# A change to a kernel

A Trainium2 kernel in raw Bass. Each change is traced through the code before it is run; then its result is given, and at the end why.

## The inputs

From the reference program:

~~~python
kernel_name = 'mk_gnn_ffn_d1_gnn_r16_0338d9'
~~~

The reference program's inputs, by name, type and shape:

~~~text
x: float32 [625, 768]
src: int32 [20000]
dst: int32 [20000]
L0_gnn_W1: float32 [768, 1024]
L0_gnn_a_src1: float32 [4, 256]
L0_gnn_a_dst1: float32 [4, 256]
L0_gnn_b1: float32 [1024]
L0_gnn_g1: float32 [1024]
L0_gnn_be1: float32 [1024]
L0_gnn_Wr1: float32 [768, 1024]
L0_gnn_br1: float32 [1024]
L0_gnn_W2: float32 [1024, 768]
L0_gnn_a_src2: float32 [1, 768]
L0_gnn_a_dst2: float32 [1, 768]
L0_gnn_b2: float32 [768]
L0_gnn_g2: float32 [768]
L0_gnn_be2: float32 [768]
L0_gnn_Wr2: float32 [1024, 768]
L0_gnn_br2: float32 [768]
L0_ffn_ln1_g: float32 [768]
L0_ffn_ln1_b: float32 [768]
L0_ffn_ln2_g: float32 [768]
L0_ffn_ln2_b: float32 [768]
L0_ffn_Wq: float32 [12, 768, 64]
L0_ffn_Wk: float32 [12, 768, 64]
L0_ffn_Wv: float32 [12, 768, 64]
L0_ffn_Wp: float32 [768, 768]
L0_ffn_bp: float32 [768]
L0_ffn_Wg: float32 [768, 8]
L0_ffn_W1: float32 [8, 768, 3072]
L0_ffn_b1: float32 [8, 3072]
L0_ffn_W2: float32 [8, 3072, 768]
L0_ffn_b2: float32 [8, 768]
~~~

## The kernel

This version passes the check below. Parts that the changes do not touch are left out, as marked.

~~~python
from contextlib import ExitStack
import concourse.bass as bass
from concourse import mybir
F32, F16, I32, U32 = mybir.dt.float32, mybir.dt.float16, mybir.dt.int32, mybir.dt.uint32
ACT = mybir.ActivationFunctionType
ALU = mybir.AluOpType
AX_X = mybir.AxisListType.X
BIG = 1e30
BANK = 512
SLOT = 2 * BANK
SLOTS = 4
def item_plan(T, HEADS, FH, FC):
    plan = [(("edges",), "D"), (("bounds",), "D")]
# ... lines 14 to 49 left out
    for t in range(T + 3):
        if t < T:
            plan.append((("proj", t), "D"))
        if 2 <= t < T + 2:
# ... lines 54 to 61 stand in the diff
                   W1, b1, W2, b2, out):
    N, D = x.shape
    NE = src.shape[0]
    P = 125
    T = N // P
    HEADS, HID = g_as1.shape
    HC = HEADS * HID
    FH, _, HS = Wq.shape
    E, _, DF = W1.shape
    KD, KH = D // 128, HC // 128
    FC = FH * HS // 128
# ... lines 73 to 77 left out
    C, CW = 6, DF // 6
    CK = CW // 128
    assert CW == BANK and C % 2 == 0
    BR = 128
    NB = T + E - 1
    assert BR * T >= N
    plan = item_plan(T, HEADS, FH, FC)
    item = {name: n for n, (name, _) in enumerate(plan)}
# ... lines 86 to 95 stand in the diff
        SW = 6144
        area = ctx.enter_context(nc.sbuf_tensor("area", [128, 6 * SW], F32))
        TW, XW, CWD = KH * (N + 1), T * D, T * N
        low = ctx.enter_context(nc.sbuf_tensor("low", [128, TW + 2 * XW + CWD], F32))
        psum = ctx.enter_context(nc.psum_tensor("psum", [128, SLOTS * SLOT], F32))
        def A(slot, at, n, parts=128):
            return area[0:parts, slot * SW + at:slot * SW + at + n]
        def v3(ap, a):
            return ap.rearrange("p (a b) -> p a b", a=a)
        T_ = low[:, 0:TW]
        X_ = low[0:P, TW:TW + XW]
        S_ = low[0:P, TW + XW:TW + 2 * XW]
# ... lines 108 to 111 left out
        total = v3(S_, T)
# ... lines 113 to 126 left out
        zero16 = A(2, 3869, BANK // 2).bitcast(F16)
# ... lines 128 to 157 left out
        ROWS = 5
        abuf = [low[0:P, TW + 2 * XW + i * N:TW + 2 * XW + (i + 1) * N] for i in range(ROWS)]
        attT = [[v3(A(4, at + part * T * 64, T * 64, P).bitcast(F16), T) for part in range(2)]
# ... lines 161 to 167 stand in the diff
        w1_s = [[v3(A(c, q * W1W, W1W).bitcast(F16), KD) for q in range(2)] for c in range(C)]
        w2_s = [[v3(A(c, 2 * W1W + q * W2W, W2W).bitcast(F16), CK) for q in range(2)] for c in range(C)]
        RING = 6
        raw = [low[:, at + q * W1W:at + (q + 1) * W1W] for at in (TW, TW + 2 * XW, TW + XW) for q in range(2)]
        assert W1W == W2W and 2 * W1W + D <= XW and 2 * W1W <= CWD
        y_o = low[:, TW + 2 * W1W:TW + 2 * W1W + D]
        xt = T_[:, 0:D]
# ... lines 175 to 185 left out
        U = len(UNITS)
# ... lines 187 to 194 left out
        smalls = ctx.enter_context(nc.sbuf_tensor("smalls", [128, 528], F32))
        carved = [0]
        def small(parts, *shape, dt=F32):
            n = 1
            for k in shape:
                n *= k
            v = smalls[0:parts, carved[0]:carved[0] + n]
            carved[0] += n
            assert carved[0] <= 528
            if dt is not F32:
                v = v.bitcast(dt)
            return v3(v, shape[0]) if len(shape) == 2 else v
        ident, ones = small(128, 128), small(128, 128)
        stats, mv = small(P, T, 12), small(P, T, 2)
        rstd, half = small(P, T), small(P, T)
        a_src, a_dst = small(P, T, HEADS), small(P, T, HEADS)
        big = small(P, 1)
# ... lines 212 to 228 stand in the diff
            v = A(2, at2[0], n, parts)
            at2[0] += n
            assert at2[0] <= SW
            return v3(v, shape[0]) if len(shape) == 2 else v
        lg, sel, cum = scratch(P, T, E), scratch(P, T, E), scratch(P, T + 1, E)
        tmx, pos_f = scratch(P, T), scratch(P, T)
        iota8, desc8, zero8 = scratch(P, E), scratch(P, E), scratch(P, E)
        nblk, nblk_sum, start, active, active_sum, order, base8, junk8 = (scratch(P, E) for _ in range(8))
        block_no, match, prod, tab_f = scratch(1, NB), scratch(1, NB, E), scratch(1, NB, E), scratch(1, 4, NB)
# ... lines 238 to 245 stand in the diff
        edges_in, rows1_in, rows2_in = sem("edges_in"), sem("rows1_in"), sem("rows2_in")
        arows1_in, arows2_in, x2_in, small_in = sem("arows1_in"), sem("arows2_in"), sem("x2_in"), sem("small_in")
        w1g_in, wr1g_in, w2g_in, wr2g_in = sem("w1g_in"), sem("wr1g_in"), sem("w2g_in"), sem("wr2g_in")
        wq_in, wk_in, wv_in, wp_in, late_in = sem("wq_in"), sem("wk_in"), sem("wv_in"), sem("wp_in"), sem("late_in")
# ... lines 250 to 252 left out
        step = sem("step")
# ... lines 254 to 262 left out
        ln_done = {n: sem(f"ln_{n}") for n in ("x0", "n1", "n2")}
        row_ok, pair_ok, neg_ok, exp_ok, prob_ok = (sem(n) for n in ("row_ok", "pair_ok", "neg_ok", "exp_ok", "prob_ok"))
        epi_a, epi_b, epi_c = sem("epi_a"), sem("epi_b"), sem("epi_c")
        summed = sem("summed")
        b2_high, b1_high, b1_ok = sem("b2_high"), sem("b1_high"), sem("b1_ok")
        zeroed = sem("zeroed")
        weights_split = sem("weights_split")
        g_high, g_low = sem("g_high"), sem("g_low")
        w_high, w_low = sem("w_high"), sem("w_low")
# ... lines 272 to 278 stand in the diff
        turned_ok = sem("turned_ok")
        xt_in, xt_used, xtT, ht_ok = sem("xt_in"), sem("xt_used"), sem("xtT"), sem("ht_ok")
# ... lines 281 to 288 stand in the diff
            return psum[0:parts, s * SLOT:s * SLOT + n]
        def free(pe, name):
            if item[name] >= SLOTS:
                who, n = emptied[item[name] - SLOTS]
                pe.wait_ge(act_emptied if who == "A" else dve_emptied, n)
        def done(eng, name):
            eng.wait_ge(made, item[name] + 1)
        def was_emptied(eng, name):
            who, n = emptied[item[name]]
            eng.wait_ge(act_emptied if who == "A" else dve_emptied, n)
        def tview(name, k, n, parts=128):
            return v3(place(name, k * 128, parts), k)[:, :, 0:n]
        def bcast(row, parts):
            return bass.AP(tensor=row.tensor, offset=row.offset, ap=[[0, parts], [1, row.shape[0]]])
        def spread(ap, shape, keep):
            steps = [[0, shape[1]], [0, shape[2]]]
# ... lines 305 to 311 stand in the diff
            wait_split(eng, a, unit_of[w, c, 1])
        HALVES = (slice(0, 64), slice(64, 128))
        AHEAD, PER_STEP = 3, U // (C + 2)
        assert U % (C + 2) == 0
        def slice_(convert, a, b, k):
            for u in range(k * PER_STEP, (k + 1) * PER_STEP):
# ... lines 318 to 325 stand in the diff
                a = eng.value_load(tab[0:1, 1, bass.ds(b, 1)], min_val=0, max_val=E - 1)
                is_first = eng.value_load(tab[0:1, 2, bass.ds(b, 1)], min_val=0, max_val=1)
                new_next = eng.value_load(tab[0:1, 3, bass.ds(b, 1)], min_val=0, max_val=1)
                SPLIT = C + 2 - AHEAD
                with eng.If(is_first > 0):
                    for s_ in range(SPLIT):
                        block_steps(b, e, s_)
                        slice_(convert, a, b, s_ + AHEAD)
                with eng.Else():
                    for s_ in range(SPLIT):
                        block_steps(b, e, s_)
                with eng.If(new_next > 0):
                    for s_ in range(SPLIT, C + 2):
                        block_steps(b, e, s_)
                        slice_(convert, a + 1, b + 1, s_ - SPLIT)
                with eng.Else():
                    for s_ in range(SPLIT, C + 2):
                        block_steps(b, e, s_)
                block_end(b)
        block = ctx.enter_context(nc.Block())
        @block.sync
        def _(sp):
            sp.dma_start(edge_i[:, 0, :], src.rearrange("(g n) -> g n", g=G)).then_inc(edges_in, 16)
            sp.dma_start(edge_i[:, 1, :], dst.rearrange("(g n) -> g n", g=G)).then_inc(edges_in, 16)
            for t in range(T):
                for r0, r1 in ((0, 112), (112, P)):
                    sp.dma_start(tok[r0:r1, t, :], x[t * P + r0:t * P + r1, :]).then_inc(x_in[t], 16)
            sp.dma_start(w1_g, g_W1.rearrange("(k p) n -> p k n", p=128)).then_inc(w1g_in, 16)
            sp.dma_start(wr1_g, g_Wr1.rearrange("(k p) n -> p k n", p=128)).then_inc(wr1g_in, 16)
            for r, a in zip(row_a, (g_as1, g_ad1)):
                sp.dma_start(r, bcast(a.rearrange("h c -> (h c)"), P)).then_inc(arows1_in, 16)
            for n, a in (("br1", g_br1), ("b1", g_b1), ("g1", g_g1), ("be1", g_be1)):
                sp.dma_start(row1[n], bcast(a, P)).then_inc(rows1_in, 16)
# ... lines 359 to 361 left out
            sp.dma_start(wg_s[:, :, :], Wg.rearrange("(k p) e -> p k e", p=128)).then_inc(small_in, 16)
            done(sp, ("count", T - 1))
            sp.dma_start(v3(staged, KH), g_W2.rearrange("(k p) n -> p k n", p=128)).then_inc(w2g_in, 16)
            sp.wait_ge(g_low, 1)
            sp.dma_start(v3(staged, KH), g_Wr2.rearrange("(k p) n -> p k n", p=128)).then_inc(wr2g_in, 16)
            sp.wait_ge(epi_c, T)
            for n, a in (("br2", g_br2), ("b2", g_b2), ("g2", g_g2), ("be2", g_be2)):
                sp.dma_start(row2[n], bcast(a, P)).then_inc(rows2_in, 16)
            for r, a in zip(row_a2, (g_as2, g_ad2)):
                sp.dma_start(r, bcast(a.rearrange("h c -> (h c)"), P)).then_inc(arows2_in, 16)
# ... lines 372 to 375 left out
            sp.wait_ge(g_low, 2)
            load_heads(staged[:, 0:KD * D], Wv, wv_in)
            done(sp, ("agg", 2, T - 1))
            for t in range(T):
                sp.dma_start(total[:, t, :], x[t * P:(t + 1) * P, :]).then_inc(x2_in, 16)
            sp.wait_ge(w_low, 1)
            load_heads(staged[:, 0:KD * D], Wq, wq_in)
            sp.wait_ge(epi_b, 2 * T)
            load_heads(wk_staged, Wk, wk_in)
            done(sp, ("KT", FC - 1))
            for q, half_ in enumerate(wp_staged):
# ... lines 387 to 399 stand in the diff
                is_first = sp.value_load(tab[0:1, 2, bass.ds(b, 1)], min_val=0, max_val=1)
# ... lines 401 to 407 stand in the diff
                            wait_split(sp, a, u - RING + U, -1)
                        if w == 1:
                            half_chunk = W1[bass.ds(e, 1), q * D // 2:(q + 1) * D // 2, c * CW:(c + 1) * CW]
# ... lines 411 to 415 left out
        def _(pool):
            n = [0]
            def link(ins):
                n[0] += 1
                ins.then_inc(pstep, 1)
                pool.wait_ge(pstep, n[0])
            link(pool.memset(ones, 0.0))
            link(pool.affine_select(out=ident, in_=ones, compare_op=ALU.not_equal, fill=1.0, base=0,
                                    pattern=[[-1, 128]], channel_multiplier=1))
# ... lines 425 to 428 left out
            link(pool.iota(iota16[:, 0:N], pattern=[[1, N]], base=0, channel_multiplier=0,
                           allow_small_or_imprecise_dtypes=True))
            link(pool.iota(first_node, pattern=[[P, T]], base=0, channel_multiplier=0,
                           allow_small_or_imprecise_dtypes=True))
            link(pool.iota(g_i[:, 0:1], pattern=[[1, 1]], base=1, channel_multiplier=1,
                           allow_small_or_imprecise_dtypes=True))
            pool.iota(g_i[:, 1:2], pattern=[[1, 1]], base=G, channel_multiplier=-1,
                      allow_small_or_imprecise_dtypes=True).then_inc(consts, 1)
            norms = [0]
            def inverse_root(t0, t1):
                norms[0] += 1
                pool.wait_ge(var_ok, norms[0])
                link(pool.tensor_scalar(rstd[:, t0:t1], mv[:, t0:t1, 1], EPS, None, ALU.add))
# ... lines 442 to 458 stand in the diff
                link(pool.tensor_copy(high_low[0], whole))
                pool.tensor_tensor(high_low[1], whole, high_low[0], ALU.subtract).then_inc(weights_split, 1)
            inverse_root(0, T)
            pool.wait_ge(rows1_in, 64)
            for t in range(T):
                pool.wait_ge(epi_a, t + 1)
                link(pool.tensor_tensor(agg1[:, t, :], agg1[:, t, :], row1["g1"], ALU.mult))
                pool.tensor_tensor(agg1[:, t, :], agg1[:, t, :], row1["be1"], ALU.add).then_inc(epi_b, 1)
# ... lines 467 to 469 left out
            for t in range(T + 1):
                if t < T:
                    pool.wait_ge(epi_a, T + t + 1)
                    link(pool.tensor_tensor(agg2[:, t, :], agg2[:, t, :], row2["g2"], ALU.mult))
                    pool.tensor_tensor(agg2[:, t, :], agg2[:, t, :], row2["be2"], ALU.add).then_inc(epi_b, 1)
# ... lines 475 to 480 left out
            pool.memset(q_places[-1], 0.0).then_inc(zeroed, 1)
            pool.wait_ge(w_low, 3)
            link(pool.memset(causal, 0.0))
            link(pool.affine_select(out=causal[:, N - P:N], in_=causal[:, N - P:N], compare_op=ALU.is_ge, fill=-BIG,
                                    base=0, pattern=[[-1, P]], channel_multiplier=1))
            pool.wait_ge(hT_low, T)
            link(pool.memset(ones16, 1.0))
            link(pool.memset(before, 1.0))
# ... lines 489 to 494 stand in the diff
                      allow_small_or_imprecise_dtypes=True).then_inc(consts, 1)
            done(pool, ("QT", FC - 1))
            pool.memset(A(4, 0, 2 * T * 128, P), 0.0).then_inc(zeroed, 1)
# ... lines 498 to 536 stand in the diff
            last = [-1]
            def emptied_by(name, ins):
                assert plan[item[name]][1] == "A" and item[name] > last[0]
                last[0] = item[name]
                ins.then_inc(act_emptied, 1)
# ... lines 542 to 551 left out
            for d in range(T):
# ... lines 553 to 556 left out
                act.sem_inc(distance_ok[d], 1)
                act.sem_inc(src_act_ready[d], 1)
                with act.Fori(0, groups) as i:
                    act.wait_ge(src_act_ready[d], i + 1)
                    act.activation(distance[:, 0:N], iota16[:, 0:N], ACT.Abs, scale=-1.0,
                                   bias=eT[:, 0, J - 1, bass.ds(lo + i, 1)]).then_inc(distance_ok[d], 1)
                    act.wait_ge(distance_ok[d], i + 2)
                    act.sem_inc(act_turn, 1)
# ... lines 565 to 574 left out
            def graph_high(loaded, high_low):
                act.wait_ge(loaded, 16)
                act.activation(high_low[0], staged, ACT.Copy, scale=SCALE_UP).then_inc(g_high, 1)
            for layer, heads in ((1, HEADS), (2, 1)):
                if layer == 2:
                    graph_high(w2g_in, w2_parts)
                    for t in range(T):
# ... lines 582 to 585 left out
                        act.activation(h1T[0][:, :, t * P:(t + 1) * P], tview(("h1T", t), KH, P), ACT.Copy).then_inc(h1_high, 1)
# ... lines 587 to 625 left out
            for t in range(T):
# ... lines 627 to 637 left out
                act.activation(hT[0][:, :, t * P:(t + 1) * P], raw_, ACT.Copy).then_inc(hT_high, 1)
# ... lines 639 to 641 left out
            act.wait_ge(zeroed, 1)
# ... lines 643 to 650 left out
            for c in range(FC):
                done(act, ("KT", c))
                act.activation(KT[0][:, c, 0:N], place(("KT", c), N), ACT.Copy, scale=1.0 / SCALE_UP).then_inc(part_high, 1)
            n = T * FH
            act.wait_ge(zeroed, 2)
            for i in range(n + 3):
                if 2 <= i < n + 2:
# ... lines 658 to 661 left out
                    act.activation(attT[i % 2][0][:, 0:k, 0:P], tview(("attT", i - 2), k, P, P),
                                   ACT.Copy).then_inc(part_high, 1)
# ... lines 664 to 671 left out
            for t in range(T):
                done(act, ("OT", t))
                act.activation(OT[0][:, :, t * P:(t + 1) * P], tview(("OT", t), KD, P), ACT.Copy).then_inc(OT_high, 1)
# ... lines 675 to 681 stand in the diff
                    ins = act.activation(h2T[:, k, t * P:(t + 1) * P], tview(("h2T", t), KD, P)[:, k, :],
                                         ACT.Identity, scale=cols[:, 2, k:k + 1], bias=cols[:, 3, k:k + 1])
                emptied_by(("h2T", t), ins)
                if t >= 1:
                    copy(("gate", t - 1), lg[:, t - 1, :], place(("gate", t - 1), E, P))
            copy(("gate", T - 1), lg[:, T - 1, :], place(("gate", T - 1), E, P))
            act.wait_ge(routed, 1)
            act.sem_inc(hid_cp, 2)
# ... lines 690 to 698 stand in the diff
            def tokens_high(b):
                act.wait_ge(turned_ok, b + 1)
                act.wait_ge(hid_mm, b * C + C)
                act.activation(ht[0], turned, ACT.Copy).then_inc(hthi_ok, 1)
            def block_steps(b, e, s_):
                if s_ < C:
                    act.wait_ge(hid_mm, b * C + (C + s_ + 1))
# ... lines 706 to 717 stand in the diff
                    act.wait_ge(hid_used, b * C + (C + c - 1))
                    act.activation(hidT[c % 2][0], v3(psum[:, (2 + c % 2) * BANK:(3 + c % 2) * BANK], CK),
                                   ACT.Copy).then_inc(hidhi_ok, 1)
# ... lines 721 to 738 stand in the diff
            def link(ins):
                n[0] += 1
                ins.then_inc(step, 1)
                dve.wait_ge(step, n[0])
            last = [-1]
            def emptied_by(name, ins):
                assert plan[item[name]][1] == "D" and item[name] > last[0]
                last[0] = item[name]
                ins.then_inc(dve_emptied, 1)
# ... lines 748 to 773 left out
            dve.sem_inc(bounds_v, 1)
            done(dve, ("edges",))
            dve.tensor_reduce(vm, place(("edges",))[0:2 * T, BANK:BANK + G], AX_X, ALU.max).then_inc(bounds_v, 1)
# ... lines 777 to 810 left out
            for d in range(T):
# ... lines 812 to 815 left out
                with dve.Fori(0, groups) as i:
                    dve.wait_ge(oh_used[d], i + 1)
                    dve.sem_inc(dve_turn, 1)
# ... lines 819 to 831 left out
                dve.tensor_tensor(diag, diag, ident[0:P, 0:P], ALU.add).then_inc(counted, 1)
# ... lines 833 to 840 left out
            def graph_attention(layer, heads, width, agg, bias_row):
                n_, before_ = heads * T, 0 if layer == 1 else HEADS * T
                source_diagonals(layer, 0)
                for i in range(n_ + 3):
# ... lines 845 to 863 left out
                    if i >= 3:
                        dve.wait_ge(inverted, g - 2)
                        h, t = divmod(i - 3, T)
                        q = slice((g - 3) % 4, (g - 3) % 4 + 1)
                        done(dve, ("agg", layer, i - 3))
                        emptied_by(("agg", layer, i - 3), dve.scalar_tensor_tensor(
# ... lines 870 to 876 stand in the diff
            variance(agg1, HC)
            for t in range(T):
                normal(agg1[:, t, :], agg1[:, t, :], t).then_inc(epi_a, 1)
            def graph_low(n, high_low):
                dve.wait_ge(g_high, n)
                dve.scalar_tensor_tensor(out=high_low[1], in0=staged, scalar=SCALE_UP, in1=high_low[0], op0=ALU.mult,
                                         op1=ALU.subtract).then_inc(g_low, 1)
            graph_low(1, w2_parts)
            for t in range(T):
# ... lines 886 to 889 left out
                dve.scalar_tensor_tensor(out=res1[:, t, :], in0=agg1[:, t, :], scalar=0.0, in1=res1[:, t, :],
                                         op0=ALU.max, op1=ALU.add).then_inc(epi_c, 1)
# ... lines 892 to 906 left out
            def weights_low(n, whole, high_low):
                dve.wait_ge(w_high, n)
                dve.scalar_tensor_tensor(out=high_low[1], in0=whole, scalar=SCALE_UP, in1=high_low[0], op0=ALU.mult,
                                         op1=ALU.subtract).then_inc(w_low, 1)
            def hT_lows(t):
                dve.wait_ge(hT_high, t + 1)
                columns = slice(t * P, (t + 1) * P)
                dve.tensor_tensor(hT[1][:, :, columns], v3(hT_raw[t % 2], KD), hT[0][:, :, columns],
                                  ALU.subtract).then_inc(hT_low, 1)
# ... lines 916 to 944 left out
            for c in range(FC):
# ... lines 946 to 948 left out
                for q, rows in enumerate(HALVES):
                    hi_, lo_ = QT[2 * c + q]
                    ins = dve.scalar_tensor_tensor(
# ... lines 952 to 960 left out
            dve.wait_ge(zeroed, 2)
# ... lines 962 to 990 left out
            for t in range(T):
                columns = slice(t * P, (t + 1) * P)
                dve.wait_ge(OT_high, t + 1)
# ... lines 994 to 1000 stand in the diff
            dve.wait_ge(late_in, LATE)
            for t in range(T):
                done(dve, ("proj", t))
                emptied_by(("proj", t), dve.scalar_tensor_tensor(
                    out=tok[:, t, :], in0=place(("proj", t), D, P), scalar=1.0 / SCALE_UP, in1=tok[:, t, :],
                    op0=ALU.mult, op1=ALU.add))
                was_emptied(dve, ("proj", t))
                link(dve.tensor_tensor(tok[:, t, :], tok[:, t, :], bp_row, ALU.add))
                variance(tok, D, t, t + 1)
# ... lines 1010 to 1017 stand in the diff
            link(dve.tensor_reduce(tmx, sel, AX_X, ALU.max))
            dve.tensor_tensor(sel16, sel, by_token(tmx), ALU.is_equal).then_inc(sel_ok, 1)
            dve.tensor_tensor(sel, sel, by_token(tmx), ALU.is_equal).then_inc(sel_ok, 1)
            done(dve, ("rank",))
            emptied_by(("rank",), dve.tensor_copy(cum, v3(place(("rank",), (T + 1) * E, P), T + 1)))
# ... lines 1023 to 1032 left out
            link(dve.tensor_tensor(order, active_sum, active, ALU.subtract))
            link(dve.tensor_scalar(base8, start, float(BR), None, ALU.mult))
            for t in range(T):
# ... lines 1036 to 1047 stand in the diff
            link(dve.tensor_tensor(prod, over(block_no, 1), over(start, 2), ALU.is_equal))
            link(dve.tensor_tensor(prod, prod, match, ALU.mult))
            link(dve.tensor_reduce(tab_f[:, 2, :], prod, AX_X, ALU.add))
            link(dve.tensor_copy(tab_f[:, 3, NB - 1:NB], zero8[0:1, 0:1]))
# ... lines 1052 to 1063 stand in the diff
                high_, low_ = unit_parts(u)
                dve.wait_ge(high_ok, a * U + (u + 1))
                dve.tensor_tensor(low_, raw_view(u), high_, ALU.subtract).then_inc(low_ok, 1)
# ... lines 1067 to 1072 left out
            def tokens_low(b):
                dve.wait_ge(hthi_ok, b + 1)
                dve.tensor_tensor(ht[1], turned, ht[0], ALU.subtract).then_inc(ht_ok, 1)
            def first_tokens(b):
                turn_in(b)
                tokens_low(b)
            def block_steps(b, e, s_):
                if s_ == 3:
                    turn_in(b + 1)
                if 1 <= s_ <= C:
                    c = s_ - 1
                    dve.wait_ge(hidhi_ok, b * C + (c + 1))
                    dve.tensor_tensor(hidT[c % 2][1], v3(psum[:, (2 + c % 2) * BANK:(3 + c % 2) * BANK], CK),
                                      hidT[c % 2][0], ALU.subtract).then_inc(hid_relu, 1)
                    if c == C - 1:
# ... lines 1088 to 1094 stand in the diff
            expert_blocks(dve, low_part, first_tokens, block_steps, block_end)
        @block.tensor
        def _(pe):
# ... lines 1098 to 1105 left out
            def product(name, k, left, right, width, parts):
                free(pe, name)
                at = 0
                while at < width:
                    w = min(BANK, width - at)
                    for q in range(k):
                        ins = pe.matmul(place(name)[0:parts, at:at + w], left(q), right(q)[:, at:at + w],
                                        start=(q == 0), stop=(q == k - 1))
                    at += w
                ins.then_inc(made, 1)
# ... lines 1116 to 1121 left out
            pe.transpose(out_e[0:2 * T, BANK:BANK + G], v_b, ident[0:G, 0:G]).then_inc(made, 1)
            pe.wait_ge(bounds_v, 2)
            pe.transpose(place(("bounds",))[0:1, 0:2 * T], vm, ident[0:2 * T, 0:2 * T]).then_inc(made, 1)
            for t in range(T):
                pe.wait_ge(ln_done["x0"], t + 1)
# ... lines 1127 to 1129 left out
            for d in range(T):
                pe.sem_inc(oh_used[d], AHEAD_G)
# ... lines 1132 to 1237 left out
            for t in range(T + 3):
# ... lines 1239 to 1241 left out
                if 2 <= t < T + 2:
                    pe.wait_ge(ln_done["n2"], t - 1)
# ... lines 1244 to 1247 left out
            pe.wait_ge(sel_ok, 1)
            free(pe, ("rank",))
            for t in range(T + 1):
                for q in range(min(t + 1, T)):
                    ins = pe.matmul(place(("rank",))[0:P, t * E:(t + 1) * E],
# ... lines 1253 to 1267 stand in the diff
            pe.sem_inc(hid_mm, C)
            pe.sem_inc(hid_used, C)
            def turn_tokens(b):
                pe.wait_ge(xt_in, b * 16 + 16)
                for k in range(KD):
                    ins = pe.transpose(psum[:, 6 * BANK + k * BR:6 * BANK + (k + 1) * BR],
# ... lines 1274 to 1280 stand in the diff
                def first_product(c):
                    if c == 0:
                        pe.wait_ge(ht_ok, b + 1)
                    wait_chunk(pe, a, 1, c)
                    pe.wait_ge(hid_cp, b * C + (c + 1))
# ... lines 1286 to 1293 left out
                def turn_hidden(c):
                    pe.wait_ge(hid_cp, b * C + (c + 3))
                    pe.wait_ge(hid_relu, b * C + (c + 1))
# ... lines 1297 to 1299 left out
                    ins.then_inc(hid_tr, 1)
                def second_product(c):
                    wait_chunk(pe, a, 2, c)
# ... lines 1303 to 1315 stand in the diff
                    if s_ < C:
                        first_product(s_)
                    if 1 <= s_ <= C:
# ... lines 1319 to 1347 left out
~~~

## The check

Each version is built for the chip and then run in the instruction-level simulator with its race detector on. The run must end, and the outputs must be finite and agree with the reference within bounds. A version can fail by a data race, a semaphore race, a deadlock, NaN or inf, wrong values, a read of memory that it has not written, or a refusal by the build. The simulator fills memory that was never written with NaN and refuses most reads of bytes that still belong to an earlier tile. The race detector takes semaphore waits and drains, with what follows from them, as order. Queue order serves between TensorE's matmuls and transposes, except in the row-tile case below; on another engine it does not order a compute instruction's write after an earlier compute instruction's read, whatever the distance. It also counts as data races, when nothing orders them, two engines on one PSUM bank and 32-partition quadrant, reads included; two matmuls from different row tiles of one tiling mode into one bank and quadrant; and two Pool instructions in which different Q7 cores both read or both write the same 16 partitions, the cores being counted from each operand's start partition. A wait on an engine's compute instruction covers its earlier compute instructions. Most reads of SBUF or PSUM bytes last written under another tensor's name are refused, padding included.

## Change 1, to the kernel above

~~~diff
--- before.py
+++ after.py
@@ -54,8 +54,7 @@
             plan.append((("h2T", t - 2), "A"))
         if t >= 3:
             plan.append((("gate", t - 3), "A"))
-    plan += [(("rank",), "D"), (("selT",), "D")]
-    plan += [(("b2sum", t), "D") for t in range(T)]
+    plan += [(("rank",), "D"), (("ids",), "D")]
     return plan
 def gnn_moe_kernel(nc, x, src, dst, g_W1, g_as1, g_ad1, g_b1, g_g1, g_be1, g_Wr1, g_br1, g_W2, g_as2, g_ad2,
                    g_b2, g_g2, g_be2, g_Wr2, g_br2, ln1_g, ln1_b, ln2_g, ln2_b, Wq, Wk, Wv, Wp, bp, Wg,
@@ -86,10 +85,10 @@
     emptied = []
     for n, (_, who) in enumerate(plan):
         emptied.append((who, sum(w == who for _, w in plan[:n + 1])))
-    hs_dram = nc.dram_tensor("sorted_tokens", [(NB + 2) * BR, D], F32, kind="Internal").ap()
-    ts_dram = nc.dram_tensor("sorted_totals", [(NB + 2) * BR, D], F32, kind="Internal").ap()
-    is_dram = nc.dram_tensor("sorted_ids", [(NB + 2) * BR, 1], I32, kind="Internal").ap()
-    NOWHERE = 1 << 20
+    n2_dram = nc.dram_tensor("token_rows", [N, D], F32, kind="Internal").ap()
+    total_dram = nc.dram_tensor("total_rows", [N, D], F32, kind="Internal").ap()
+    NOWHERE = 2048
+    assert N < NOWHERE
     with ExitStack() as ctx:
         def sem(name):
             return ctx.enter_context(nc.semaphore(name))
@@ -161,7 +160,7 @@
                 for at in (0, T * 128)]
         n2 = v3(A(5, 0, T * D, P), T)
         h2T = v3(A(4, 0, KD * N), KD)
-        b2_s = A(2, 4096, D, E)
+        b2_rows = A(2, 4096, D, 64 + E)
         b1_rows = A(3, 2 * KW + N + D + P + QW + 1, CW, 112)
         assert 2 * KW + N + D + P + QW + 1 + CW <= SW and E * C == 48
         W1W, W2W = KD * CW // 2, CK * D // 2
@@ -212,17 +211,14 @@
         negm, rsum, rinv = small(P, 4), small(P, 4), small(P, 4)
         cols = small(128, 4, KD)
         wg_s = small(128, KD, E)
-        pos_i = small(P, T, dt=U32)
-        token_id = small(P, T, dt=I32)
-        ids = small(128, 1, dt=U32)
+        token_id = small(P, T)
         tab = small(1, 4, NB, dt=I32)
         nblocks = small(1, 1, dt=I32)
         at3 = 4096 + 2 * N + 4 * J * G
         g_i, mm_s, v_b = A(3, at3, 2, G), A(3, at3 + 2, 2, G), A(3, at3 + 4, 2 * T, G)
         first_node, touches = A(3, at3 + 14, T, G), A(3, at3 + 19, T, G)
         vm, rr, ri = A(3, at3 + 24, 1, 2 * T), A(3, at3 + 25, 2 * T, 1), A(3, at3 + 35, 2 * T, 1).bitcast(I32)
-        nowhere = A(3, at3 + 45, NB + 2).bitcast(I32)
-        assert at3 + 45 + NB + 2 <= SW
+        assert at3 + 45 <= SW
         at2 = [5120]
         def scratch(parts, *shape):
             n = shape[0] * (shape[1] if len(shape) == 2 else 1)
@@ -238,8 +234,16 @@
         before = A(3, 2 * KW + N + D, PP // 2, P).bitcast(F16)[:, 0:P]
         ones16 = scratch(P, PP // 2).bitcast(F16)[:, 0:P]
         sel16 = v3(scratch(P, T * E // 2).bitcast(F16), T)
-        selT = A(2, 0, T * 64).bitcast(F16)
-        b2_parts = [A(2, T * 64 + q * D // 2, D // 2).bitcast(F16) for q in range(2)]
+        reached, here = scratch(P, T, NB + 1), scratch(P, T, NB)
+        first_rows, row_in, block_of = scratch(P, NB + 1), scratch(P, T), scratch(P, T)
+        iota128 = scratch(P, 64).bitcast(F16)
+        here16 = v3(scratch(P, T * NB // 2).bitcast(F16), T)
+        ids_f = scratch(128, NB)
+        row_hot = v3(A(2, 0, T * 64, P).bitcast(F16), T)
+        b2_parts = T_[0:112, 3760:3760 + D // 2].bitcast(F16)
+        ids_all = T_[:, 3760 + D // 2:3760 + D // 2 + NB + 3].bitcast(U32)
+        ids_now, ids_next = (T_[:, k:k + 1].bitcast(U32) for k in (3760 + D // 2 + NB + 3, 3760 + D // 2 + NB + 4))
+        assert KD * (N + 1) <= 3760 and 3760 + D // 2 + NB + 5 <= 4400
         b1_parts = T_[0:112, 4400:4400 + CW // 2].bitcast(F16)
         b1_pick = T_[0:112, 4400 + CW // 2:4400 + CW // 2 + E * C // 2].bitcast(F16)
         x_in = [sem(f"x_in{t}") for t in range(T)]
@@ -272,7 +276,7 @@
         h1_high, hT_high, hT_low, OT_high = sem("h1_high"), sem("hT_high"), sem("hT_low"), sem("OT_high")
         inverted = sem("inverted")
         sc_exp, part_high = sem("sc_exp"), sem("part_high")
-        y1_ok, routed, padded, scattered = sem("y1_ok"), sem("routed"), sem("padded"), sem("scattered")
+        y1_ok, routed, n2_out, total_out = sem("y1_ok"), sem("routed"), sem("n2_out"), sem("total_out")
         raw_in = [sem(f"raw_in{q}") for q in range(RING)]
         high_ok, low_ok = sem("high_ok"), sem("low_ok")
         hthi_ok = sem("hthi_ok")
@@ -281,8 +285,8 @@
         hid_mm, hid_cp, hid_tr, hid_relu, hid_used = (sem(n) for n in ("hid_mm", "hid_cp", "hid_tr", "hid_relu", "hid_used"))
         hidhi_ok = sem("hidhi_ok")
         y_cp, y_out, rest_in = sem("y_cp"), sem("y_out"), sem("rest_in")
-        tokens_drained, go = sem("tokens_drained"), sem("go")
-        ids_scattered, totals_scattered = sem("ids_scattered"), sem("totals_scattered")
+        go = sem("go")
+        spots_ok, ids_ok, ids_copied = sem("spots_ok"), sem("ids_ok"), sem("ids_copied")
         sel_ok = sem("sel_ok")
         def place(name, n=SLOT, parts=128):
             s = item[name] % SLOTS
@@ -305,7 +309,8 @@
             steps[keep - 1] = [1, shape[keep]]
             return bass.AP(tensor=ap.tensor, offset=ap.offset, ap=[[ap.ap[0][0], shape[0]], *steps])
         PARTS = ((0, 0), (0, 1), (1, 0))
-        LATE = 16 * (2 + 2 * C + 2)
+        LATE = 16 * (3 + 2 * C + 2)
+        ROWS_OUT = 32 * T
         def wait_split(eng, a, u, back_=0):
             eng.wait_ge(low_ok, a * U + (1 + back_) * U + u + 1)
         def wait_chunk(eng, a, w, c):
@@ -318,8 +323,9 @@
                 convert(a, b, u)
         def expert_blocks(eng, convert, first_tokens, block_steps, block_end):
             blocks = eng.value_load(nblocks[0:1, 0:1], min_val=1, max_val=NB)
+            slice_(convert, 0, 0, 0)
             first_tokens(0)
-            for k in range(AHEAD):
+            for k in range(1, AHEAD):
                 slice_(convert, 0, 0, k)
             with eng.Fori(0, blocks) as b:
                 e = eng.value_load(tab[0:1, 0, bass.ds(b, 1)], min_val=0, max_val=E - 1)
@@ -387,13 +393,20 @@
                 sp.dma_start(v3(half_, KD // 2), Wp[q * D // 2:(q + 1) * D // 2, :].rearrange("(k p) n -> p k n", p=128))\
                     .then_inc(wp_in, 16)
             sp.dma_start(bp_row, bcast(bp, P)).then_inc(late_in, 16)
-            sp.dma_start(b2_s, b2).then_inc(late_in, 16)
+            for p0 in (0, 64):
+                sp.dma_start(b2_rows[p0:p0 + E, :], b2).then_inc(late_in, 16)
             for p0, chunks in ((0, C), (E * C, 2), (64, C)):
                 for c in range(chunks):
                     sp.dma_start(b1_rows[p0 + c * E:p0 + (c + 1) * E, :], b1[:, c * CW:(c + 1) * CW]).then_inc(late_in, 16)
+            for t in range(T):
+                sp.wait_ge(ln_done["n2"], t + 1)
+                for r0, r1 in ((0, 112), (112, P)):
+                    sp.dma_start(n2_dram[t * P + r0:t * P + r1, :], n2[r0:r1, t, :]).then_inc(n2_out, 16)
+                sp.wait_ge(summed, t + 1)
+                for r0, r1 in ((0, 112), (112, P)):
+                    sp.dma_start(total_dram[t * P + r0:t * P + r1, :], total[r0:r1, t, :]).then_inc(total_out, 16)
             sp.wait_ge(routed, 1)
             blocks = sp.value_load(nblocks[0:1, 0:1], min_val=1, max_val=NB)
-            sp.wait_ge(summed, T)
             with sp.Fori(0, blocks) as b:
                 e = sp.value_load(tab[0:1, 0, bass.ds(b, 1)], min_val=0, max_val=E - 1)
                 a = sp.value_load(tab[0:1, 1, bass.ds(b, 1)], min_val=0, max_val=E - 1)
@@ -401,7 +414,7 @@
                 with sp.If(is_first > 0):
                     for u, (w, c, q) in enumerate(UNITS):
                         if u == 4:
-                            sp.wait_ge(totals_scattered, 16 * T)
+                            sp.wait_ge(total_out, ROWS_OUT)
                         if u >= RING:
                             wait_split(sp, a, u - RING)
                         else:
@@ -442,17 +455,6 @@
                 pool.tensor_tensor(rstd[:, t0:t1], rstd[:, t0:t1], half[:, t0:t1], ALU.pow).then_inc(rstd_ok, 1)
             for t in range(T):
                 inverse_root(t, t + 1)
-            pool.wait_ge(wr1g_in, 16)
-            zeros = zero16.bitcast(F32)
-            zsrc = bass.AP(tensor=zeros.tensor, offset=zeros.offset, ap=[[zeros.ap[0][0], 128], [0, NB + 2], [1, 256]])
-            for rows in (hs_dram, ts_dram):
-                for c in range(0, D, 256):
-                    pool.dma_start(rows.rearrange("(q p) n -> p q n", p=BR)[:, :, c:c + 256],
-                                   zsrc).then_inc(padded, 16)
-            link(pool.iota(token_id, pattern=[[P, T]], base=0, channel_multiplier=1))
-            link(pool.memset(ids, NOWHERE))
-            link(pool.memset(nowhere, NOWHERE))
-            pool.dma_start(is_dram.rearrange("(p q) n -> p (q n)", p=BR), nowhere).then_inc(padded, 16)
             def split(loaded, n, whole, high_low):
                 pool.wait_ge(loaded, n)
                 link(pool.tensor_scalar(whole, whole, SCALE_UP, None, ALU.mult))
@@ -489,6 +491,14 @@
             link(pool.affine_select(out=before, in_=before, compare_op=ALU.is_gt, fill=0.0,
                                     base=0, pattern=[[1, P]], channel_multiplier=-1))
             link(pool.memset(zero8, 0.0))
+            link(pool.memset(ids_all, NOWHERE))
+            link(pool.memset(ids_now, NOWHERE))
+            link(pool.iota(token_id, pattern=[[P, T]], base=-NOWHERE, channel_multiplier=1,
+                           allow_small_or_imprecise_dtypes=True))
+            link(pool.iota(first_rows, pattern=[[BR, NB + 1]], base=0, channel_multiplier=0,
+                           allow_small_or_imprecise_dtypes=True))
+            link(pool.iota(iota128, pattern=[[1, 128]], base=0, channel_multiplier=0,
+                           allow_small_or_imprecise_dtypes=True))
             link(pool.iota(block_no, pattern=[[1, NB]], base=0, channel_multiplier=0, allow_small_or_imprecise_dtypes=True))
             link(pool.iota(iota8, pattern=[[1, E]], base=0, channel_multiplier=0, allow_small_or_imprecise_dtypes=True))
             pool.iota(desc8, pattern=[[-1, E]], base=E, channel_multiplier=0,
@@ -498,39 +508,53 @@
             for q in range(2):
                 rows = slice(q * KD * D // 2, (q + 1) * KD * D // 2)
                 split(wp_in, 32, wp_staged[q], [part[:, rows] for part in wp_parts])
-            done(pool, ("OT", 0))
-            pool.memset(A(2, 0, T * 64 + D), 0.0).then_inc(zeroed, 1)
+            pool.memset(b2_parts, 0.0).then_inc(zeroed, 1)
             for t in range(T):
                 inverse_root(t, t + 1)
-            pool.wait_ge(padded, 32 * (D // 256) + 16)
-            pool.wait_ge(ln_done["n2"], T)
-            pool.wait_ge(routed, 1)
-            for t in range(T):
-                pool.indirect_dma_start(hs_dram, bass.IndirectOffsetOnAxis(ap=pos_i[:, t:t + 1], axis=0),
-                                        n2[:, t, :], None).then_inc(scattered, 16)
-            for t in range(T):
-                pool.indirect_dma_start(is_dram, bass.IndirectOffsetOnAxis(ap=pos_i[:, t:t + 1], axis=0),
-                                        token_id[:, t:t + 1], None).then_inc(ids_scattered, 16)
-            was_emptied(pool, ("b2sum", T - 1))
-            for t in range(T):
-                pool.indirect_dma_start(ts_dram, bass.IndirectOffsetOnAxis(ap=pos_i[:, t:t + 1], axis=0),
-                                        total[:, t, :], None).then_inc(totals_scattered, 16)
-            pool.wait_ge(scattered, 16 * T)
+            done(pool, ("proj", T - 1))
+            link(pool.memset(xt, 0.0))
             pool.wait_ge(summed, T)
             link(pool.memset(y_o, 0.0))
+            def fetch_tokens(column, copies):
+                pool.tensor_copy(ids_next, column).then_inc(ids_copied, 1)
+                pool.wait_ge(ids_copied, copies)
+                pool.sem_inc(go, 1)
+                pool.indirect_dma_start(xt, None, n2_dram, bass.IndirectOffsetOnAxis(ap=ids_next, axis=0),
+                                        bounds_check=N - 1, oob_is_err=False).then_inc(xt_in, 16)
+            def fetch_rest(column, copies):
+                pool.tensor_copy(ids_now, column).then_inc(ids_copied, 1)
+                pool.wait_ge(ids_copied, copies)
+                pool.sem_inc(go, 1)
+                pool.indirect_dma_start(y_o, None, total_dram, bass.IndirectOffsetOnAxis(ap=ids_now, axis=0),
+                                        bounds_check=N - 1, oob_is_err=False).then_inc(rest_in, 16)
             def send_rows():
-                pool.indirect_dma_start(out, bass.IndirectOffsetOnAxis(ap=ids, axis=0), y_o, None,
+                pool.indirect_dma_start(out, bass.IndirectOffsetOnAxis(ap=ids_now, axis=0), y_o, None,
                                         bounds_check=N - 1, oob_is_err=False).then_inc(y_out, 16)
+            pool.wait_ge(n2_out, ROWS_OUT)
+            pool.wait_ge(ids_ok, 1)
+            fetch_tokens(ids_all[:, 1:2], 1)
+            pool.wait_ge(routed, 1)
             blocks = pool.value_load(nblocks[0:1, 0:1], min_val=1, max_val=NB)
+            pool.wait_ge(total_out, ROWS_OUT)
+            pool.wait_ge(ht_ok, 1)
+            fetch_tokens(ids_all[:, 2:3], 2)
             with pool.Fori(0, blocks) as b:
                 pool.wait_ge(y_cp, b + 1)
                 pool.sem_inc(go, 1)
                 send_rows()
+                pool.wait_ge(y_out, b * 16 + 16)
+                pool.sem_inc(go, 1)
+                fetch_rest(ids_all[:, bass.ds(b + 1, 1)], b * 2 + 3)
+                pool.wait_ge(ht_ok, b + 2)
+                pool.sem_inc(go, 1)
+                fetch_tokens(ids_all[:, bass.ds(b + 3, 1)], b * 2 + 4)
             blocks = pool.value_load(nblocks[0:1, 0:1], min_val=1, max_val=NB)
             pool.wait_ge(y_cp, blocks + 1)
             pool.sem_inc(go, 1)
             send_rows()
             pool.wait_ge(y_out, blocks * 16 + 16)
+            pool.sem_inc(go, 1)
+            pool.wait_ge(xt_in, blocks * 16 + 32)
             pool.sem_inc(go, 1)
         @block.scalar
         def _(act):
@@ -675,7 +699,9 @@
             act.wait_ge(late_in, LATE)
             act.activation(b1_parts, b1_rows, ACT.Copy).then_inc(b1_high, 1)
             act.wait_ge(zeroed, 3)
-            act.activation(b2_parts[0][0:E], b2_s, ACT.Copy).then_inc(b2_high, 1)
+            for p0 in (0, 64):
+                ins = act.activation(b2_parts[p0:p0 + E], b2_rows[p0:p0 + E], ACT.Copy)
+            ins.then_inc(b2_high, 1)
             for t in range(T):
                 done(act, ("h2T", t))
                 for k in range(KD):
@@ -690,9 +716,9 @@
             def high_part(a, b, u):
                 w, c, q = UNITS[u]
                 if c == C - 1:
-                    act.wait_ge(scattered, 16 * T)
+                    act.wait_ge(n2_out, ROWS_OUT)
                 if c == 2:
-                    done(act, ("b2sum", T - 1))
+                    was_emptied(act, ("ids",))
                 act.wait_ge(raw_in[u % RING], a * (U // RING * 16) + (u // RING + 1) * 16)
                 act.wait_ge(hid_mm if w == 1 else hid_used, b * C + (c + 1))
                 act.activation(unit_parts(u)[0], raw_view(u), ACT.Copy).then_inc(high_ok, 1)
@@ -706,12 +732,6 @@
                     act.wait_ge(hid_tr, b * C + (s_ + 1))
                     act.activation(hid[s_ % 2], psum[:, (s_ % 2) * BANK:(s_ % 2 + 1) * BANK],
                                    ACT.Relu).then_inc(hid_cp, 1)
-                if s_ == 4:
-                    act.wait_ge(ids_scattered, 16 * T)
-                    act.wait_ge(totals_scattered, 16 * T)
-                    act.wait_ge(y_out, b * 16 + 16)
-                    act.dma_start(y_o, ts_dram[bass.ds(b * BR, BR), :]).then_inc(rest_in, 16)
-                    act.dma_start(ids, is_dram.bitcast(U32)[bass.ds(b * BR, BR), :]).then_inc(rest_in, 16)
                 if 1 <= s_ <= C:
                     c = s_ - 1
                     act.wait_ge(hid_tr, b * C + (c + 3))
@@ -721,18 +741,8 @@
                 if s_ == C:
                     tokens_high(b + 1)
             def block_end(b):
-                act.wait_ge(ht_ok, b + 2)
-                act.dma_start(xt, hs_dram[bass.ds(b * BR + 2 * BR, BR), :]).then_inc(xt_in, 16)
-            act.wait_ge(scattered, 16 * T)
-            act.dma_start(xt, hs_dram[0:BR, :]).then_inc(xt_in, 16)
-            def first_tokens(b):
-                tokens_high(b)
-                act.wait_ge(ht_ok, b + 1)
-                act.dma_start(xt, hs_dram[BR:2 * BR, :]).then_inc(xt_in, 16)
-            expert_blocks(act, high_part, first_tokens, block_steps, block_end)
-            blocks = act.value_load(nblocks[0:1, 0:1], min_val=1, max_val=NB)
-            act.wait_ge(xt_in, blocks * 16 + 32)
-            act.sem_inc(tokens_drained, 1)
+                pass
+            expert_blocks(act, high_part, tokens_high, block_steps, block_end)
         @block.vector
         def _(dve):
             n = [0]
@@ -870,7 +880,6 @@
                             out=agg[:, t, h * width:(h + 1) * width], in0=place(("agg", layer, i - 3), width, P),
                             scalar=rinv[:, q], in1=bias_row[:, h * width:(h + 1) * width], op0=ALU.mult, op1=ALU.add))
                 was_emptied(dve, ("agg", layer, n_ - 1))
-            dve.wait_ge(padded, 32 * (D // 256) + 16)
             dve.wait_ge(rows1_in, 64)
             dve.wait_ge(absent_ok, T)
             graph_attention(1, HEADS, HID, agg1, row1["b1"])
@@ -994,7 +1003,7 @@
                 emptied_by(("OT", t), dve.tensor_tensor(OT[1][:, :, columns], tview(("OT", t), KD, P),
                                                         OT[0][:, :, columns], ALU.subtract))
             dve.wait_ge(b2_high, 1)
-            link(dve.tensor_tensor(b2_parts[1][0:E], b2_s, b2_parts[0][0:E], ALU.subtract))
+            dve.tensor_tensor(b2_parts[64:64 + E], b2_rows[64:64 + E], b2_parts[64:64 + E], ALU.subtract).then_inc(b1_ok, 1)
             dve.wait_ge(b1_high, 1)
             dve.tensor_tensor(b1_parts[64:112], b1_rows[64:112], b1_parts[64:112], ALU.subtract).then_inc(b1_ok, 1)
             dve.tensor_tensor(b1_pick, ident[0:112, 0:E * C], ident[0:112, 64:112], ALU.add).then_inc(b1_ok, 1)
@@ -1010,8 +1019,8 @@
                 normal(n2[:, t, :], tok[:, t, :], t).then_inc(ln_done["n2"], 1)
                 dve.tensor_tensor(total[:, t, :], total[:, t, :], tok[:, t, :], ALU.add).then_inc(summed, 1)
             was_emptied(dve, ("gate", T - 1))
-            def by_token(ap):
-                return bass.AP(tensor=ap.tensor, offset=ap.offset, ap=[ap.ap[0], [1, T], [0, E]])
+            def by_token(ap, n=E):
+                return bass.AP(tensor=ap.tensor, offset=ap.offset, ap=[ap.ap[0], [1, T], [0, n]])
             link(dve.tensor_reduce(tmx, lg, AX_X, ALU.max))
             link(dve.tensor_tensor(sel, lg, by_token(tmx), ALU.is_equal))
             link(dve.tensor_tensor(sel, sel, spread(desc8, (P, T, E), 2), ALU.mult))
@@ -1036,12 +1045,22 @@
                 link(dve.tensor_tensor(cum[:, t, :], cum[:, t, :], base8, ALU.add))
                 link(dve.tensor_tensor_reduce(junk8, cum[:, t, :], sel[:, t, :], 1.0, 0.0, ALU.mult, ALU.add,
                                               pos_f[:, t:t + 1]))
-            link(dve.tensor_copy(pos_i, pos_f))
+            link(dve.tensor_tensor(reached, by_token(pos_f, NB + 1), spread(first_rows, (P, T, NB + 1), 2), ALU.is_ge))
+            link(dve.tensor_reduce(block_of, reached[:, :, 1:NB + 1], AX_X, ALU.add))
+            link(dve.scalar_tensor_tensor(out=row_in, in0=block_of, scalar=float(-BR), in1=pos_f, op0=ALU.mult, op1=ALU.add))
+            for t in range(T):
+                dve.tensor_scalar(row_hot[:, t, :], iota128, row_in[:, t:t + 1], None, ALU.is_equal)
+            link(dve.tensor_tensor(here, reached[:, :, 0:NB], reached[:, :, 1:NB + 1], ALU.subtract))
+            dve.tensor_tensor(here16, here, by_token(token_id, NB), ALU.mult).then_inc(spots_ok, 1)
             def over(ap, keep):
                 return spread(ap, (1, NB, E), keep)
             link(dve.tensor_tensor(match, over(block_no, 1), over(start, 2), ALU.is_ge))
             link(dve.tensor_tensor(prod, over(block_no, 1), over(nblk_sum, 2), ALU.is_lt))
             link(dve.tensor_tensor(match, match, prod, ALU.mult))
+            done(dve, ("ids",))
+            emptied_by(("ids",), dve.tensor_scalar(ids_f, place(("ids",), NB), float(NOWHERE), None, ALU.add))
+            was_emptied(dve, ("ids",))
+            dve.tensor_copy(ids_all[:, 1:NB + 1], ids_f).then_inc(ids_ok, 1)
             for q, what in enumerate((iota8, order)):
                 link(dve.tensor_tensor(prod, match, over(what, 2), ALU.mult))
                 link(dve.tensor_reduce(tab_f[:, q, :], prod, AX_X, ALU.add))
@@ -1052,12 +1071,7 @@
             link(dve.tensor_copy(tab_f[:, 3, 0:NB - 1], tab_f[:, 2, 1:NB]))
             link(dve.tensor_copy(tab, tab_f))
             dve.tensor_copy(nblocks, nblk_sum[0:1, E - 1:E]).then_inc(routed, 1)
-            done(dve, ("selT",))
-            emptied_by(("selT",), dve.tensor_copy(v3(selT, T)[0:E, :, 0:P], tview(("selT",), T, P, E)))
-            for t in range(T):
-                done(dve, ("b2sum", t))
-                dve.wait_ge(summed, T)
-                emptied_by(("b2sum", t), dve.tensor_tensor(total[:, t, :], place(("b2sum", t), D, P), total[:, t, :], ALU.add))
+            dve.wait_ge(routed, 1)
             dve.sem_inc(hid_relu, 2)
             dve.sem_inc(low_ok, U)
             def low_part(a, b, u):
@@ -1088,7 +1102,7 @@
                         tokens_low(b + 1)
             def block_end(b):
                 dve.wait_ge(hid_used, b * C + 2 * C)
-                dve.wait_ge(rest_in, b * 32 + 32)
+                dve.wait_ge(rest_in, b * 16 + 16)
                 dve.tensor_tensor(v3(y_o, 2), v3(psum[:, 4 * BANK:6 * BANK], 2)[:, :, 0:D // 2], v3(y_o, 2),
                                   ALU.add).then_inc(y_cp, 1)
             dve.sem_inc(y_cp, 1)
@@ -1253,15 +1267,11 @@
                                     before if q == t else ones16, sel16[:, q, :],
                                     start=(q == 0), stop=(q == min(t, T - 1)))
             ins.then_inc(made, 1)
-            free(pe, ("selT",))
-            pe.wait_ge(sel_ok, 2)
-            for t in range(T):
-                ins = pe.transpose(place(("selT",))[0:E, t * 128:t * 128 + P], sel[:, t, :], ident[0:P, 0:P])
+            free(pe, ("ids",))
+            pe.wait_ge(spots_ok, 1)
+            for t in range(T):
+                ins = pe.matmul(place(("ids",), NB), row_hot[:, t, :], here16[:, t, :], start=(t == 0), stop=(t == T - 1))
             ins.then_inc(made, 1)
-            was_emptied(pe, ("selT",))
-            for t in range(T):
-                product(("b2sum", t), 2, lambda k: selT[:, t * 128:t * 128 + P], lambda k: b2_parts[k], D, P)
-            was_emptied(pe, ("b2sum", T - 1))
             pe.wait_ge(routed, 1)
             blocks = pe.value_load(nblocks[0:1, 0:1], min_val=1, max_val=NB)
             pe.sem_inc(hid_tr, 2)
@@ -1274,7 +1284,7 @@
                                        xt[:, k * 128:(k + 1) * 128], ident)
                 ins.then_inc(xt_used, 1)
             turn_tokens(0)
-            pe.wait_ge(b1_ok, 2)
+            pe.wait_ge(b1_ok, 3)
             with pe.Fori(0, blocks) as b:
                 e = pe.value_load(tab[0:1, 0, bass.ds(b, 1)], min_val=0, max_val=E - 1)
                 a = pe.value_load(tab[0:1, 1, bass.ds(b, 1)], min_val=0, max_val=E - 1)
@@ -1303,13 +1313,17 @@
                     pe.wait_ge(hid_relu, b * C + (c + 3))
                     if c == 0:
                         pe.wait_ge(y_cp, b + 1)
+                        for q in range(2):
+                            pe.matmul(psum[:, (4 + q) * BANK:(4 + q) * BANK + D // 2],
+                                      b1_pick[:, bass.ds(e, 1)].broadcast_to([112, BR]),
+                                      b2_parts[:, q * D // 2:(q + 1) * D // 2], start=True, stop=False)
                     for j in range(CK):
                         for x_, w_ in PARTS:
                             for q in range(2):
                                 ins = pe.matmul(psum[:, (4 + q) * BANK:(4 + q) * BANK + D // 2],
                                                 hidT[c % 2][x_][:, j, :],
                                                 w2_s[c][w_][:, j, q * D // 2:(q + 1) * D // 2],
-                                                start=(c == 0 and j == 0 and x_ + w_ == 0),
+                                                start=False,
                                                 stop=(c == C - 1 and j == CK - 1 and x_ == 1))
                     ins.then_inc(hid_used, 1)
                 for s_ in range(C + 2):
~~~

### Trace

1. Hunks in order.
- Plan: items `selT` and `b2sum` give way to `ids`.
- DRAM: `n2_dram`, `total_dram` [N, D] replace three sorted tensors; `NOWHERE = 2048`.
- `b2_rows` spans 64+E partitions of slot 2.
- `smalls`: `pos_i`, `ids` go; `token_id` becomes fp32; in slot 3 `nowhere` goes.
- New scratch `reached`, `here`, `first_rows`, `row_in`, `block_of`, `iota128`, `here16`, `ids_f`; `row_hot` in slot 2; `b2_parts`, `ids_all`, `ids_now`, `ids_next` in `T_`.
- Semaphores `n2_out`, `total_out`, `spots_ok`, `ids_ok`, `ids_copied`; `LATE` gains 16; `ROWS_OUT`.
- `expert_blocks`: slice 0 runs before `first_tokens`.
- SP: two `b2` loads, stores of `n2` and `total`, one wait dropped, one renamed.
- Pool: padding removed; new memsets and iotas; gathers replace scatters.
- ACT: two `b2` copies, new waits in `high_part`, its DMAs removed.
- DVE: `padded` wait removed, `b2` low part, id computation, `rest_in` count.
- PE: `ids` matmul, `b1_ok` 3, bias matmuls open banks 4 and 5.

2. Sizes. `E * C == 48` gives E = 8; DF = 3072, CK = 4. `first_node` spans offsets 14 to 19, so T = 5, N = 625, NB = 12. `2 * W1W + D <= XW` reads 4D + D <= 5D when KD = D/128 and D = 768 (W1W = 1536 = W2W, 3072 + 768 = 3840). KD = 6, ROWS_OUT = 160.

3. Do the new asserts hold? 6 × 626 = 3756 <= 3760; 3760 + 384 + 17 = 4161 <= 4400. Scratch in words from 5120: old items 40+40+48, 10, 24, 64, 12+96+96+48 = 478; `ones16` about 63 (PP is left out); `sel16` 20; total 561. New: 65+60, 13+5+5, 64, 30, 12 = 254. The sum is 815 of 1024 words, 3260 of 4096 bytes. `smalls` shrinks by 6 words.

4. `LATE`. Printed loads on `late_in`: `bp_row`, two of `b2`, 6+2+6 of `b1`: 17, and 3 + 12 + 2 = 17.

5. Are `b2_parts` bytes free when Pool clears them? The memset lost `done(pool, ("OT", 0))`, which guarded slot 2. The new target is `T_` words 3760 to 4144. The memset follows `split(wp_in, 32, ...)`; SP issues those loads after `done(sp, ("KT", FC - 1))`, and Pool has passed `done(pool, ("QT", FC - 1))`. The id memsets follow `pool.wait_ge(hT_low, T)`. The gap begins above KD × (N+1), the size of the high/low transposed layout. The other views of `T_` are left out. ACT waits `zeroed` 3, the same count as before, and DVE waits `b2_high`.

6. Bias values. Rows 0:8 hold the fp16 high part, rows 64:72 become `b2_rows - high`, both inputs starting at partition 64. `b1_pick` column e is `ident[:, e] + ident[:, 64 + e]`, selecting rows e and 64+e: high plus low. All 112 rows were zeroed, so no NaN multiplies a zero. PE waits `b1_ok` 3, and three DVE increments are printed. Each bias matmul writes 384 columns of its own bank with `start=True`, after `y_cp >= b + 1`; later matmuls add. `block_end` adds the banks unscaled, so the bias needs no factor.

7. Ids. `reached[j]` is pos >= 128j; pos = 300 gives `block_of` 2, `row_in` 44, `here[2]` = 1. `token_id` = p + 125t − 2048 lies in −2048 to −1424, integers fp16 holds exactly. The matmul yields id − 2048 or 0; adding 2048 gives the id or 2048 > N−1, which `bounds_check` skips. The five unlinked `row_hot` writes are covered by `spots_ok`, incremented by a later DVE instruction. `row_hot` and `iota128` are [125, 128] per tile. The printed iotas precede the `consts` increment; DVE's wait on it is left out. Slot 2 is overwritten by `high_part` at c == 2 only after `was_emptied(act, ("ids",))`; `ids_f` and `tab_f` reads precede `routed`.

8. Pool loop counts. `ids_all` has 15 columns; column j+1 holds block j, columns 0, 13, 14 stay 2048. `ids_copied`: 1, 2, then b=0 gives 3, 4, b=5 gives 13, 14. At b = 11 the columns read are 12 and 14, in range. `y_cp` starts at 1: trip 0 sends with all ids 2048, waits `y_out` 16, fetches block 0's totals; DVE waits `rest_in` b×16+16. The send after the loop carries the last block. `xt_in` ends at 16 × (blocks + 2), matching the final wait.

9. Is `ids_next` overwritten while a gather reads it? The second copy waits `ht_ok` 1, which follows PE's `xt_in` 16 wait through `turned_ok` and `hthi_ok`; trip b waits `ht_ok` b+2, behind `xt_in` 16b+32. The body of `turn_in` is left out. The same chain protects `xt`. `ids_now` is rewritten after `y_out`, and the previous `rest_in` gather is behind `y_cp`. The Trainium skill, "GPSIMD Engine Reference", says consecutive Pool instructions are no barrier; each copy is followed by a wait on `ids_copied`, and all operands start at partition 0.

10. `xt` and `y_o` memsets. Skipped rows keep zeros or older finite rows. `xt` is `T_` words 0:768; it is cleared after `done(pool, ("proj", T - 1))`, so PE's reads of earlier contents there are over, and DVE's `OT` reads precede `variance`, which Pool awaited. `y_o` starts at TW + 3072, the place of `tok[:, 4]`. Its last readers are `normal` and the `total` add; `summed >= T` comes from the later one.

11. SP dropped `sp.wait_ge(summed, T)`; the store loop ends with `summed >= t + 1` at t = 4, the same value. `raw[4]`, `raw[5]` lie over `total`, and u == 4 waits `total_out` 160, the full count. `n2` in slot 5 is overwritten at c == 5 after `n2_out` 160. The Trainium skill, "DMA: Bandwidth & Descriptors", warns against partial counts on a shared semaphore; both are awaited only at the total.

12. Does the reordering deadlock? Slice 0 needs `raw_in` (SP past `routed`) and `hid_mm` pre-incremented by PE after `routed`, before `turn_tokens(0)`. If slice 0 held u == 4, `total_out` depends only on earlier SP stores. Pool's first fetch needs `ids_ok`, raised before `routed`. Trip b's rest fetch precedes its `ht_ok` b+2 wait, and `tokens_low(b + 1)` precedes `block_end(b)`. No cycle appears.

13. Removed waits. `padded` ordered the DMA read of `zero16` before DVE's reuse; that read is gone. PE lost `was_emptied(("b2sum", T - 1))`; `routed` now follows the emptying of `rank` and `ids` on DVE and of `gate`. `dve.wait_ge(routed, 1)` orders DVE's own `nblocks` read. `sel_ok` 2 is no longer awaited; the fp32 `sel` write is covered by the later `emptied_by(("rank",))` and links.

14. Weighing. No printed line shows a race, a miscount or an illegal operand. The riskiest new access is the early memset and later use of `T_` words 3760 to 4161, closed by `pool.wait_ge(hT_low, T)`, by the assert on KD × (N+1) and by `zeroed` 3; next are the gathers over `ids_next`, closed by `pool.wait_ge(ht_ok, b + 2)`. The version is expected to pass.

Verdict before the run: it passes the check (chance of passing: 66 in 100).

### Result

The version passed the check. It also gave the right result on a Trainium2 chip.

## Why change 1 passed

A near version failed with a data race:

~~~text
RaceCondition: Single-core race (core 0)
READ(smalls) without proper synchronization with prior op WRITE(smalls) which is DVE instruction #1064, but this READ is only synchronized with DVE instructions through #1063.
Prior Instruction I-4138 : DVE TensorCopy wait:S[step]>=126 out=[dt.int32@smalls_set+514:[[528, 1], [1, 1]]] in=[dt.float32@area_set+17585:[[36864, 1], [1, 1]]]  update:S[routed]++1
Current Instruction I-4143 : DVE TensorLoad out=[R[DVE_tmp_load_smalls_4142]] in=[dt.int32@smalls_set+514:[[528, 1], [1, 1]]] 
~~~

From that version to this one:

~~~diff
--- before.py
+++ after.py
@@ -1072,4 +1072,5 @@
             link(dve.tensor_copy(tab, tab_f))
             dve.tensor_copy(nblocks, nblk_sum[0:1, E - 1:E]).then_inc(routed, 1)
+            dve.wait_ge(routed, 1)
             dve.sem_inc(hid_relu, 2)
             dve.sem_inc(low_ok, U)
~~~

The easiest place to break was VectorE's own read of `nblocks`. DVE writes it with `dve.tensor_copy(nblocks, nblk_sum[0:1, E - 1:E]).then_inc(routed, 1)` and reads it back in `expert_blocks` through `eng.value_load(nblocks[0:1, 0:1], ...)`. In the earlier kernel the removed `selT` and `b2sum` block stood between them: PE awaited DVE's later `selT` copy in `was_emptied(pe, ("selT",))` before its `b2sum` products, and DVE awaited those products in `done(dve, ("b2sum", t))`. That likely supplied the order. With the block gone, `dve.wait_ge(routed, 1)` supplies it.

The near version lacks that line, and the message names the pair: I-4138, the TensorCopy that updates `routed` and writes `smalls_set+514`, against I-4143, the DVE TensorLoad of the same word. The load is synchronized only through #1063, the linked `tab` copy; the write is #1064. Moving `slice_(convert, 0, 0, 0)` does not help, because the load is the first line of `expert_blocks`.

The rule comes from the message and the check: a read must follow a wait or an explicit drain that covers the write, on the same engine too. The Trainium skill, "VectorE: DVE Perf Modes", agrees: it measured stale reads between consecutive DVE instructions without a semaphore. The near version on a chip: not run.

The trace in hindsight. The forecast was right. Step 13 decided it: it listed some of the removed waits and named `dve.wait_ge(routed, 1)` as ordering DVE's own `nblocks` read, the pair of the near version's message. Step 14 ranked two other accesses as riskier and left this one out. Steps 3, 5, 7 and 9 rested on left-out lines (`PP`, the other views of `T_`, DVE's wait on `consts`, `turn_in`); step 12 did not know how many units slice 0 holds. The pass settles these doubts for the tested inputs in the simulator, and the chip run gave right values.

To carry over. When a change removes a block between an engine's write of a value and the same engine's `value_load` of it, check that a wait or an explicit drain that covers the write still stands before the load. Waits that the removed block carried may have been the only order.
